# Layer-0 message table kept as one fp32 row per node instead of a three-way bf16 split, with the gather ring, one-hot tiles and segment-sum matmuls changed to match

A Trainium2 kernel in raw Bass, reviewed for correctness before it was run.

## The reference

~~~python
import numpy as np
import jax
import jax.numpy as jnp
def _softmax(x, axis=-1):
    return jax.nn.softmax(x, axis=axis)
def _gelu(x):
    return jax.nn.gelu(x, approximate=True)
def _silu(x):
    return jax.nn.silu(x)
def _sigmoid(x):
    return jax.nn.sigmoid(x)
def _layernorm(x, axis=-1, eps=1e-05):
    m = jnp.mean(x, axis=axis, keepdims=True)
    v = jnp.var(x, axis=axis, keepdims=True)
    return (x - m) / jnp.sqrt(v + eps)
def _scatter_add(tgt, idx, src, axis=0):
    return tgt.at[idx].add(src)
def _segment_sum(src, seg, n):
    return jax.ops.segment_sum(src, seg, n)
kernel_name = 'mk_gnn_preln_d2_gnn_r8_fc941c'
def setup_inputs(seed: int=0):
    np.random.seed(seed)
    _w = jnp.asarray
    def _rec_inputs():
        import jax
        import jax.numpy as jnp
        _gk = jax.random.key(seed)
        x = -0.0003713 + 1 * jax.random.normal(jax.random.fold_in(_gk, 1), (6250, 128), jnp.float32)
        src = jax.random.randint(jax.random.fold_in(_gk, 2), (200000,), 0, 6250, jnp.int32)
        dst = jnp.minimum((6250 * jax.random.uniform(jax.random.fold_in(_gk, 3), (200000,)) ** 2.0).astype(jnp.int32), 49999)
        _o = jnp.argsort(dst, stable=True)
        src = src[_o]
        dst = dst[_o]
        return (x, src, dst)
    x, src, dst = _rec_inputs()
    def _L0_gnn_setup():
        import jax, jax.numpy as jnp
        import numpy as np
        N = 12500
        E = 80000
        D = 128
        U = 128
        key = jax.random.key(seed)
        k1, k2, k3 = jax.random.split(key, 3)
        x = jax.random.normal(k1, (N, D), dtype=jnp.float32)
        edge_index = jax.random.randint(k2, (2, E), 0, N, dtype=jnp.int32)
        limit = np.sqrt(6.0 / (2 * D + U)).astype(np.float32)
        kernel = jax.random.uniform(k3, (2 * D, U), dtype=jnp.float32, minval=-limit, maxval=limit)
        bias = jnp.zeros((U,), dtype=jnp.float32)
        return {'x': x, 'edge_index': edge_index, 'kernel': kernel, 'bias': bias}
    _L0_gnn_all = _L0_gnn_setup()
    _L0_gnn_in = {k: v for k, v in _L0_gnn_all.items() if k in ('kernel', 'bias')}
    del _L0_gnn_all
    def _L1_gnn_setup():
        import jax, jax.numpy as jnp
        import numpy as np
        D_MODEL = 128
        N_HEADS = 8
        HEAD_DIM = D_MODEL // N_HEADS
        N_NODES = 6250
        N_EDGES = 80000
        key = jax.random.key(seed)
        ks = jax.random.split(key, 10)
        sd = 1.0 / np.sqrt(D_MODEL)
        return {'node_embeds': jax.random.normal(ks[0], (N_NODES, D_MODEL), dtype=jnp.float32), 'edge_index': jax.random.randint(ks[1], (2, N_EDGES), 0, N_NODES, dtype=jnp.int64), 'Wq': jax.random.uniform(ks[2], (D_MODEL, D_MODEL), jnp.float32, -sd, sd), 'bq': jax.random.uniform(ks[3], (D_MODEL,), jnp.float32, -sd, sd), 'Wk': jax.random.uniform(ks[4], (D_MODEL, D_MODEL), jnp.float32, -sd, sd), 'bk': jax.random.uniform(ks[5], (D_MODEL,), jnp.float32, -sd, sd), 'Wv': jax.random.uniform(ks[6], (D_MODEL, D_MODEL), jnp.float32, -sd, sd), 'bv': jax.random.uniform(ks[7], (D_MODEL,), jnp.float32, -sd, sd), 'gamma': jnp.ones((D_MODEL,), jnp.float32), 'beta': jnp.zeros((D_MODEL,), jnp.float32)}
    _L1_gnn_all = _L1_gnn_setup()
    _L1_gnn_in = {k: v for k, v in _L1_gnn_all.items() if k in ('Wq', 'bq', 'Wk', 'bk', 'Wv', 'bv', 'gamma', 'beta')}
    del _L1_gnn_all
    return {'x': x, 'src': src, 'dst': dst, 'L0_gnn_kernel': _L0_gnn_in['kernel'], 'L0_gnn_bias': _L0_gnn_in['bias'], 'L1_gnn_Wq': _L1_gnn_in['Wq'], 'L1_gnn_bq': _L1_gnn_in['bq'], 'L1_gnn_Wk': _L1_gnn_in['Wk'], 'L1_gnn_bk': _L1_gnn_in['bk'], 'L1_gnn_Wv': _L1_gnn_in['Wv'], 'L1_gnn_bv': _L1_gnn_in['bv'], 'L1_gnn_gamma': _L1_gnn_in['gamma'], 'L1_gnn_beta': _L1_gnn_in['beta']}
def reference(x, src, dst, L0_gnn_kernel, L0_gnn_bias, L1_gnn_Wq, L1_gnn_bq, L1_gnn_Wk, L1_gnn_bk, L1_gnn_Wv, L1_gnn_bv, L1_gnn_gamma, L1_gnn_beta):
    import jax
    import jax.numpy as jnp
    def _L0_gnn_ref(x, edge_index, kernel, bias):
        import jax, jax.numpy as jnp
        import numpy as np
        N = 12500
        E = 80000
        D = 128
        U = 128
        n = x.shape[0]
        e = edge_index.shape[1]
        self_idx = jnp.arange(n, dtype=edge_index.dtype)
        row = jnp.concatenate([edge_index[0], self_idx])
        col = jnp.concatenate([edge_index[1], self_idx])
        ew = jnp.concatenate([jnp.ones((e,), x.dtype), jnp.full((n,), 2.0, x.dtype)])
        msg = x[col] * ew[:, None]
        sums = jax.ops.segment_sum(msg, row, num_segments=n)
        cnt = jax.ops.segment_sum(jnp.ones_like(ew), row, num_segments=n)
        reduced = sums / jnp.maximum(cnt, 1.0)[:, None]
        h = jnp.concatenate([reduced, x], axis=1) @ kernel + bias
        return jax.nn.relu(h)
    def _L1_gnn_ref(node_embeds, edge_index, Wq, bq, Wk, bk, Wv, bv, gamma, beta):
        import jax, jax.numpy as jnp
        import numpy as np
        D_MODEL = 128
        N_HEADS = 8
        HEAD_DIM = D_MODEL // N_HEADS
        N_NODES = 6250
        N_EDGES = 80000
        num_nodes = node_embeds.shape[0]
        rows, cols = (edge_index[0], edge_index[1])
        src = node_embeds[rows]
        tgt = node_embeds[cols]
        q = (src @ Wq.T + bq).reshape(-1, N_HEADS, HEAD_DIM)
        k = (tgt @ Wk.T + bk).reshape(-1, N_HEADS, HEAD_DIM)
        v = (tgt @ Wv.T + bv).reshape(-1, N_HEADS, HEAD_DIM)
        att = jnp.einsum('ehd,ehd->eh', q, k) / jnp.sqrt(jnp.float32(HEAD_DIM))
        exp_att = jnp.exp(jnp.clip(att, -10.0, 10.0))
        att_sum = jax.ops.segment_sum(exp_att, rows, num_segments=num_nodes)
        att_norm = exp_att / (att_sum[rows] + 1e-08)
        weighted_v = (att_norm[..., None] * v).reshape(-1, D_MODEL)
        out = jax.ops.segment_sum(weighted_v, rows, num_segments=num_nodes)
        out = out + node_embeds
        mu = jnp.mean(out, axis=-1, keepdims=True)
        var = jnp.mean(jnp.square(out - mu), axis=-1, keepdims=True)
        out = (out - mu) * jax.lax.rsqrt(var + 1e-06) * gamma + beta
        return out
    edge_index = jnp.stack([src, dst])
    h = jnp.maximum(_layernorm(x, axis=-1), 0.0)
    x = x + _L0_gnn_ref(h, edge_index, L0_gnn_kernel, L0_gnn_bias)
    h = jnp.maximum(_layernorm(x, axis=-1), 0.0)
    x = x + _L1_gnn_ref(h, edge_index, L1_gnn_Wq, L1_gnn_bq, L1_gnn_Wk, L1_gnn_bk, L1_gnn_Wv, L1_gnn_bv, L1_gnn_gamma, L1_gnn_beta)
    return x
_drawn_inputs = setup_inputs
def setup_inputs(seed=0):
    import zlib
    import numpy as np
    out = dict(_drawn_inputs(seed))
    spreads = {'L0_gnn_bias': (0.0, 0.1), 'L1_gnn_gamma': (1.0, 0.2), 'L1_gnn_beta': (0.0, 0.1)}
    factors = {'L1_gnn_Wq': 7.647, 'L1_gnn_bq': 8.0, 'L1_gnn_Wk': 7.51, 'L1_gnn_bk': 8.0}
    for name, (base, spread) in spreads.items():
        noise = np.random.default_rng([zlib.crc32(name.encode()), seed]).standard_normal(out[name].shape)
        drawn = base * np.exp(spread * noise) if base else spread * noise
        out[name] = jnp.asarray(drawn.astype(out[name].dtype))
    for name, factor in factors.items():
        out[name] = (out[name] * factor).astype(out[name].dtype)
    return out
~~~

## The kernel before

This version passed the check below.

Parts that the change does not touch are left out, as marked.

~~~python
from contextlib import ExitStack
import numpy as np
import concourse.bass as bass
from concourse import mybir
P = 128
FP32 = mybir.dt.float32
BF16 = mybir.dt.bfloat16
FP16 = mybir.dt.float16
I32 = mybir.dt.int32
ALU = mybir.AluOpType
ACT = mybir.ActivationFunctionType
AX = mybir.AxisListType
N_NODES = 6250
N_EDGES = 200000
D = 128
HEADS = 8
HEAD_DIM = D // HEADS
W = D + HEADS
BINS = -(-N_NODES // P)
NODE_SLOTS = BINS * P
LAST_NODES = N_NODES - (BINS - 1) * P
FULL = N_EDGES // P
TAIL = N_EDGES - FULL * P
COLS = FULL + 2
PAD_SRC = (1 << 14) - 1
T = 122
CHUNKS = -(-COLS // T)
BLK = 8
JS = 16
RB = 4
RANK_GROUPS = -(-BINS // RB)
PB = 6
OB = 42
ROWLEN = RB * T
BIG = 32768
tiles_of = lambda k: min(T, COLS - k * T)
pieces = lambda n, m: [(a, min(a + m, n)) for a in range(0, n, m)]
G = 3
slot_tiles = lambda k: -(-(min((k + 1) * T * P, N_EDGES) - k * T * P) // P)
cuts0 = lambda k: slot_tiles(k) + BINS - 1
groups0 = lambda k: -(-cuts0(k) // G)
members = lambda k, g: min(G, cuts0(k) - g * G)
INC = G * groups0(0) + 2
RING0 = 64
OHR = 6
GLOT = 4
GSEMS = 18
LAG0 = 3
ROW = 3 * D + 2
W0 = D + 1
PAIRS = -(-BINS // 2)
LOT = 8
LOTS = -(-BINS // LOT)
TILES = (N_EDGES + BINS * (P - 1)) // P
RUN = T * P
CAPT = -(-(N_EDGES + RUN + P) // P)
LOCAL = P * P + RUN
RUN_LOT = 12
GROUPS = -(-TILES // G)
TT = 13
SLOT_TILES = TT * P
assert GROUPS * G <= SLOT_TILES and slot_tiles(0) + 1 <= P
assert SLOT_TILES - N_EDGES // P <= P
REGS = 24
RING1 = 8
LANES = 2
LAG1 = 4
NT = 4
NODE_STEPS = -(-BINS // NT)
# ... lines 70 to 76 left out
def build(nc, x, src, dst, k0, b0, wq, bq, wk, bk, wv, bv, gamma, beta, out):
    def sb(name, shape, dt):
        return nc.sbuf_tensor(name, shape, dt).__enter__()
    def sbp(phase, name, shape, dt):
        return phase.enter_context(nc.sbuf_tensor(name, shape, dt))
    def sem(name):
        return nc.semaphore(name).__enter__()
    def after(v, c, n=None):
        v.wait_ge(c.sem, c.n if n is None else n)
    dram = lambda name, shape, dt: nc.dram_tensor(name, shape, dt, kind="Internal").ap()
    local_d = dram("sorted_chunk", [2, LOCAL], I32)
    bins_d = dram("slots_by_bin", [(BINS * CAPT + P) * P], I32)
    base_d = dram("tile_bases", [2, 2, RANK_GROUPS * RB, T], FP16)
    bin_d = dram("bin_of_tile", [SLOT_TILES], I32)
    lane_d = dram("lane_of_slot", [SLOT_TILES * P], BF16)
    hk_d = dram("hk_table", [NODE_SLOTS, ROW], BF16)
    kv_d = dram("kv_table", [NODE_SLOTS, 2 * D], FP32)
    bank = [nc.psum_tensor(f"bank{i}", [P, 512], FP32).__enter__() for i in range(8)]
    ident = sb("ident", [P, P], FP32)
    identb = sb("identb", [P, P], BF16)
    iota1 = sb("iota1", [P, P], FP32)
    my_lane = sb("my_lane", [P, 1], FP32)
    stats = sb("stats", [P, BINS, 6], FP32)
    mv = sb("mv", [P, BINS, 2], FP32)
    rstd = sb("rstd", [P, BINS], FP32)
    nbias = sb("nbias", [P, BINS], FP32)
    k0_s = sb("k0_s", [P, 2, D], FP32)
    wn = sb("wn", [P, 3, D], FP32)
    wT = sb("wT", [P, 3, D], FP32)
    acc = sb("acc", [P, BINS, W], FP32)
    placed = ExitStack()
    vT = sbp(placed, "vT", [P, CHUNKS, P], FP32)
    nat_row = sbp(placed, "nat_row", [P, TT], I32)
    sorting = ExitStack()
    bin_b = sbp(sorting, "bin_b", [P, COLS], FP16)
    pcs = sbp(sorting, "pcs", [P, 2, COLS], FP16)
    lb = sbp(sorting, "lb", [P, CHUNKS, BINS + 1], FP32)
    ones_b = sbp(sorting, "ones_b", [P, P], FP16)
    earlier = sbp(sorting, "earlier", [P, P], FP16)
    rank_w = sbp(sorting, "rank_w", [P, P], FP16)
    sel = sbp(sorting, "sel", [2 * RANK_GROUPS, RANK_GROUPS, P], FP16)
    iota_b = sbp(sorting, "iota_b", [P, BINS, OB], FP16)
    iota_l = sbp(sorting, "iota_l", [P, P], FP16)
    tcol = sbp(sorting, "tcol", [P, 1], FP32)
    tcol_less = sbp(sorting, "tcol_less", [P, 1], FP32)
    tcol_b = sbp(sorting, "tcol_b", [P, 1], BF16)
    iota_i = sbp(sorting, "iota_i", [P, INC], FP32)
    iota_256 = sbp(sorting, "iota_256", [P, INC], FP32)
    bin_at = sbp(sorting, "bin_at", [P, BINS], FP32)
    tile_id = sbp(sorting, "tile_id", [P, TT], FP32)
    got = sbp(sorting, "got", [P, RING0, ROW], BF16)
    xs0 = got[:, :, :].rearrange("p a b -> p (a b)")[:, 0:2 * BINS * D].bitcast(FP32)\
        .rearrange("p (n f) -> p n f", f=D)
    s_zero = sem("s_zero")
    s_x = sem("s_x")
    quads = pieces(TT, 4)
    s_nat = [sem(f"s_nat{i}") for i in range(len(quads))]
    zeros = vT[:, :, :].rearrange("p a b -> p (a b)")
    zero_h = zeros[0:2 * RANK_GROUPS, 0:ROWLEN // 2].bitcast(FP16)
    with ExitStack() as phase:
        src_i = sbp(phase, "src_i", [P, COLS], I32)
        dst_e = sbp(phase, "dst_e", [P, COLS], I32)
        tmp_i = sbp(phase, "tmp_i", [P, COLS], I32)
        s_wl = sem("s_wl")
# ... lines 141 to 144 left out
        with nc.Block() as block:
            c_pool = Count(sem("s_const"))
            @block.sync
            def _(sp):
# ... lines 149 to 157 left out
                sp.dma_start(xs0[:, 0:BINS - 1, :],
                             x[0:head, :].rearrange("(n p) f -> p n f", p=P)).then_inc(s_x, 16)
                sp.dma_start(xs0[0:LAST_NODES, BINS - 1, :], x[head:N_NODES, :]).then_inc(s_x, 16)
            @block.scalar
            def _(a):
# ... lines 163 to 187 left out
            def _(v):
                c = Count(sem("s_v1"))
                v.memset(src_i[:, FULL:COLS], PAD_SRC).then_inc(s_pad, 1)
                v.memset(dst_e[:, FULL:COLS], 0).then_inc(s_pad, 1)
                v.memset(xs0[:, BINS - 1, :], 0.0).then_inc(s_xpad, 1)
                v.wait_ge(s_edge, 64)
                v.wait_ge(s_pad, 2)
# ... lines 195 to 211 left out
    with ExitStack() as phase:
# ... lines 213 to 245 left out
        te = table("te", [BINS - 1], FP32)
        cmp = table("cmp", [2, BINS - 1], FP32)
        cuts = table("cuts", [2], FP32)
        lohi = table("lohi", [2], FP32)
        since = table("since", [INC], FP32)
        pick = table("pick", [INC], BF16)
        binT = table("binT", [BLK, JS], BF16)
        negx = table("negx", [2, INC], FP32)
        slot_f = sbp(phase, "slot_f", [1, INC], I32)
        slot_row = sbp(phase, "slot_row", [1, 2, INC], I32)
        bin0_row = sbp(phase, "bin0_row", [1, 2, INC], I32)
        away = table("away", [2, G, P], BF16)
        oh0 = table("oh0", [OHR, G, P], BF16)
        hn = table("hn", [2, 2, D], FP32)
        hT = table("hT", [2, 2, P], FP32)
        rest = table("rest", [4, 2, D], FP32)
        hk3 = table("hk3", [2 * LOT, ROW], BF16)
        reach = oh[:, :, :, :].rearrange("p a b t -> p (a b t)").bitcast(FP32)[:, 0:TT * BINS]\
            .rearrange("p (n m) -> p n m", m=BINS)
        cum = table("cum", [BINS], FP32)
        nb = table("nb", [BINS], FP32)
        run_row = sbp(phase, "run_row", [1, 2, 2, BINS], I32)
        end_row = sbp(phase, "end_row", [1, BINS], I32)
        tl_i = table("tl_i", [BINS], I32)
        tl = table("tl", [BINS], FP32)
        tend = table("tend", [BINS], FP32)
        step_b = table("step_b", [BINS], FP32)
        ones_t = table("ones_t", [BINS], FP32)
        bt_f = table("bt_f", [TT], FP32)
        bt_i = table("bt_i", [TT], I32)
        moved = table("moved", [TT], FP32)
        s_more = sem("s_more")
        s_wT = sem("s_wT")
        s_wTr = sem("s_wTr")
        s_var0 = sem("s_var0")
        s_root0 = sem("s_root0")
        s_ln0 = sem("s_ln0")
        s_hn = sem("s_hn")
        s_tr0 = sem("s_tr0")
        s_hT0 = sem("s_hT0")
        s_hk = sem("s_hk")
        s_hi = sem("s_hi")
        s_rest = sem("s_rest")
        s_mid = sem("s_mid")
        s_lo = sem("s_lo")
        s_hkw = sem("s_hkw")
        s_oh = sem("s_oh")
        s_cnt = sem("s_cnt")
        s_cntb = sem("s_cntb")
        s_pre = sem("s_pre")
        s_nb = sem("s_nb")
        s_lb = sem("s_lb")
        s_lbr = sem("s_lbr")
        s_pread = sem("s_pread")
        s_base = sem("s_base")
        s_bw = [sem(f"s_bw{i}") for i in range(2)]
        s_row = [sem(f"s_row{i}") for i in range(2)]
# ... lines 303 to 335 left out
        added = [sum(cuts0(i) for i in range(k)) + g * G for k in range(CHUNKS) for g in range(groups0(k))]
        lots_of = lambda k: pieces(slot_tiles(k), GLOT)
        lot0 = [sum(len(lots_of(i)) for i in range(k)) for k in range(CHUNKS + 1)]
        lot_size = [b - a for k in range(CHUNKS) for a, b in lots_of(k)]
        arrived = lambda n: 16 * sum(lot_size[n % GSEMS:n + 1:GSEMS])
        last_use = lambda k, t: group0[k] + min((t + BINS - 1) // G, groups0(k) - 1)
        def where(tile):
            k = max(i for i in range(CHUNKS) if tile0[i] <= tile)
            return k, tile - tile0[k]
        step_at = lambda g, n: [i for i in range(n) if 1 + 3 * i // 2 == g]
        stage_at = lambda n, j: 1 + 3 * n // 2 + 2 * j
        turn_groups = lambda k: max(groups0(k - 1) if k else 0,
                                    stage_at(len(pieces(tiles_of(k), PB)), 4) if k < CHUNKS else 0)
        nodes = lambda u: range(2 * u, min(2 * u + 2, BINS))
        first_ranks = [(4 + i, bins_of[a:b]) for i, (a, b) in enumerate(pieces(RANK_GROUPS, 3))]
        NEXT = 4 + len(first_ranks)
        assert NEXT + step0[1] >= PAIRS + 5
        total0 = lambda u: bank[(5, 6, 7, 3)[u % 4]]
        with nc.Block() as block:
            @block.sync
            def _(sp):
                sp.wait_ge(s_zset, 1)
                for i in range(2):
                    sp.dma_start(base_d[i, :, :, :].rearrange("l (g b) t -> (l g) (b t)", b=RB), zero_h)\
                      .then_inc(s_zero, 16)
                for i in range(2):
                    sp.dma_start(local_d[i, P * P:LOCAL].rearrange("(p c) -> p c", c=P), zeros[0:T, 0:P].bitcast(I32))\
                      .then_inc(s_zero, 16)
                slots_at = bins_d.rearrange("(r c) -> r c", c=P)
                sp.dma_start(slots_at[BINS * CAPT:BINS * CAPT + P, :], zeros[:, 0:P].bitcast(I32)).then_inc(s_zero, 16)
                sp.wait_ge(s_zero, 16 * 5)
                def base_rows(k):
# ... lines 368 to 376 left out
                    sp.dma_start(rows[:, k % 2, :, :].rearrange("q b t -> q (b t)"),
                                 base_d[k % 2, :, :, :].rearrange("l (g b) t -> (l g) (b t)", b=RB))\
                      .then_inc(s_row[k % 2], 16)
                def numbers(row, top):
                    _, regs = nc.values_load_multi_w_load_instructions(
                        row, engines=[mybir.EngineType.SP], min_val=0, max_val=top,
# ... lines 383 to 411 left out
                    for i in range(b - a):
                        sp.dma_start(bins_d[bass.ds(to[i], P)], bins_d[BINS * CAPT * P:BINS * CAPT * P + P])\
                          .then_inc(s_end, 16)
                sp.wait_ge(s_btab, 1)
                with nc.allow_non_contiguous_dma("one tile's bin to a partition"):
                    sp.dma_start(bin_d.rearrange("(c p) -> p c", p=P), bt_i[:, :]).then_inc(s_bw2, 16)
                sp.wait_ge(s_bw2, 16)
            @block.gpsimd
            def _(g):
                c = Count(sem("s_gc"))
                iota = lambda t, **k: c.inc(g.iota(t, allow_small_or_imprecise_dtypes=True, **k))
                c.inc(g.memset(sel[:, :, :], 0.0))
                c.inc(g.memset(hk3[:, :, 3 * D:ROW], 0.0))
                iota(iota_i[:, :], pattern=[[1, INC]], base=0, channel_multiplier=0)
                iota(iota_256[:, :], pattern=[[256, INC]], base=0, channel_multiplier=0)
                after(g, c)
                c.inc(g.affine_select(out=sel[:, :, :], in_=sel[:, :, :], compare_op=ALU.not_equal,
                                      fill=128.0, base=0, pattern=[[-1, RANK_GROUPS], [0, P]],
                                      channel_multiplier=1))
                c.inc(g.memset(hk3[:, :, 3 * D:3 * D + 1], 1.0))
                after(g, c)
                c.inc(g.affine_select(out=sel[:, :, :], in_=sel[:, :, :], compare_op=ALU.not_equal,
                                      fill=1.0, base=-RANK_GROUPS, pattern=[[-1, RANK_GROUPS], [0, P]],
                                      channel_multiplier=1))
                c.inc(g.affine_select(out=rank_w[:, :], in_=earlier[:, :], compare_op=ALU.not_equal,
                                      fill=float(BIG), base=0, pattern=[[-1, P]], channel_multiplier=1))
                c.inc(g.tensor_copy(identb[:, :], ident[:, :]))
                c.inc(g.tensor_copy(tcol_b[:, :], tcol[:, :]))
                iota(bin_at[:, :], pattern=[[CAPT, BINS]], base=0, channel_multiplier=0)
                iota(tile_id[:, :], pattern=[[P, TT]], base=0, channel_multiplier=1)
                after(g, c)
                g.sem_inc(s_more, 1)
                def split_low(u):
                    m = len(nodes(u))
                    s = slice(2 * u % (2 * LOT), 2 * u % (2 * LOT) + m)
                    g.wait_ge(s_mid, u + 1)
                    g.tensor_tensor(out=hk3[:, s, 2 * D:3 * D], in0=rest[:, u % 4, 0:m, :], in1=hk3[:, s, D:2 * D],
                                    op=ALU.subtract).then_inc(s_lo, 1)
                hk_view = hk_d.rearrange("(n p) f -> p n f", p=P)
                for u in range(PAIRS):
                    split_low(u)
                    n1 = min(2 * (u + 1), BINS)
                    if n1 % LOT == 0 or n1 == BINS:
                        n0 = (n1 - 1) // LOT * LOT
                        m = n0 // LOT
                        g.wait_ge(s_lo, u + 1)
                        g.dma_start(hk_view[:, n0:n1, :], hk3[:, m % 2 * LOT:m % 2 * LOT + n1 - n0, :])\
                         .then_inc(s_hkw, 16)
                g.wait_ge(s_hkw, 16 * LOTS)
                for k in range(CHUNKS):
                    g.wait_ge(s_dst, k + 1)
                    for m, (a, b) in enumerate(lots_of(k)):
                        if tile0[k] + b - 1 >= RING0:
                            g.wait_ge(s_m0, last_use(*where(tile0[k] + b - 1 - RING0)) + 1)
                        for t in range(a, b):
                            g.indirect_dma_start(out=got[:, (tile0[k] + t) % RING0, :], out_offset=None, in_=hk_d,
                                                 in_offset=bass.IndirectOffsetOnAxis(dst0[:, k % 2, t:t + 1], 0))\
                             .then_inc(s_g[(lot0[k] + m) % GSEMS], 16)
                g.wait_ge(s_zero, 16 * 5)
# ... lines 471 to 480 left out
            def _(v):
# ... lines 482 to 508 left out
                def bases(k):
# ... lines 510 to 524 left out
                    v.tensor_copy(hl[:, k % 2, :, 0:m], hl_i[:, :, 0:m]).then_inc(s_base, 1)
                def ranks(k, lot):
                    m = tiles_of(k)
                    for b0, b1 in lot:
# ... lines 529 to 535 left out
                def digits(k):
# ... lines 537 to 541 left out
                    if k:
                        v.wait_ge(s_val, 2 * step0[k])
                    c.inc(v.tensor_scalar(out=pos_i[:, 0:m], in0=pos[:, 0:m], scalar1=float(-BIG), scalar2=None,
                                          op0=ALU.add))
# ... lines 546 to 563 left out
                def values(q):
# ... lines 565 to 572 left out
                    v.tensor_tensor(
                        out=val[:, q % 2, :, :, 0:b - a],
                        in0=pw[:, :, :, a:b].rearrange("p l w t -> p (l w) t").unsqueeze(2).to_broadcast(shape),
                        in1=oh_j[:, :, a:b].unsqueeze(1).to_broadcast(shape), op=ALU.mult).then_inc(s_val, 1)
                def slots(k):
                    v.wait_ge(s_low, k + 1)
                    after(v, c)
                    v.scalar_tensor_tensor(out=vv[:, :], in0=bank[4][:, P:2 * P], scalar=1024.0, in1=low[:, :],
                                           op0=ALU.mult, op1=ALU.add).then_inc(s_v, 1)
                    v.wait_ge(s_v, k + 1)
                    c.inc(v.tensor_copy(v_i[:, :], vv[:, :]))
# ... lines 584 to 667 left out
                def add(k, g):
# ... lines 669 to 671 left out
                        v.wait_ge(s_rows, k + 1)
                        n = min(REGS, cuts0(k) - i0)
                        _, regs[0] = nc.values_load_multi_w_load_instructions(
                            bin0_row[0:1, k % 2, i0:i0 + n], engines=[mybir.EngineType.DVE], min_val=0,
                            max_val=BINS - 1, skip_runtime_bounds_check_because="a count of 48 comparisons")
                    v.wait_ge(s_m0, u + 1)
                    for i in range(members(k, g)):
                        if u or i:
                            v.wait_ge(s_a0, added[u] + i)
                        o = acc[:, bass.ds(regs[0][(i0 + i) % REGS], 1), 0:W0].rearrange("p a b -> p (a b)")
                        v.tensor_tensor(out=o, in0=o, in1=total0(u)[:, i * W0:(i + 1) * W0], op=ALU.add)\
                         .then_inc(s_a0, 1)
                def split_rest(u):
                    m = len(nodes(u))
                    v.wait_ge(s_hi, u + 1)
                    if u >= 4:
                        v.wait_ge(s_lo, u - 3)
                    v.scalar_tensor_tensor(out=rest[:, u % 4, 0:m, :], in0=acc[:, 2 * u:2 * u + m, 0:D], scalar=0.5,
                                           in1=hk3[:, 2 * u % (2 * LOT):2 * u % (2 * LOT) + m, 0:D],
                                           op0=ALU.mult, op1=ALU.subtract).then_inc(s_rest, 1)
                def pair(u):
                    if 0 <= u - 3 < PAIRS:
                        split_rest(u - 3)
                def bin_tables():
                    v.wait_ge(s_rank, RANK_GROUPS * CHUNKS)
                    after(v, c)
                    v.tensor_tensor(out=end_row[:, :], in0=cum[0:1, :], in1=bin_at[0:1, :], op=ALU.add)\
                     .then_inc(s_ends, 1)
                    c.inc(v.tensor_scalar(out=tl_i[:, :], in0=cum[:, :], scalar1=float(P - 1), scalar2=None,
                                          op0=ALU.add))
                    c.inc(v.memset(ones_t[:, :], 1.0))
                    after(v, c)
                    c.inc(v.tensor_scalar(out=tl_i[:, :], in0=tl_i[:, :], scalar1=7, scalar2=None,
                                          op0=ALU.arith_shift_right))
                    after(v, c)
                    c.inc(v.tensor_copy(tl[:, :], tl_i[:, :]))
                    after(v, c)
                    c.inc(v.tensor_tensor_scan(out=tend[:, :], data0=ones_t[:, :], data1=tl[:, :], initial=0.0,
                                               op0=ALU.mult, op1=ALU.add))
                    c.inc(v.tensor_scalar(out=step_b[:, :], in0=tl[:, :], scalar1=-1.0, scalar2=float(CAPT),
                                          op0=ALU.mult, op1=ALU.add))
                    after(v, c)
                    shape = [P, TT, BINS]
# ... lines 715 to 736 left out
                     .then_inc(s_var0, 1)
                def scale():
                    v.wait_ge(s_root0, 1)
                    c.inc(v.reciprocal(out=rstd[:, :], in_=rstd[:, :]))
                    after(v, c)
                    v.scalar_tensor_tensor(out=nbias[:, :], in0=mv[:, :, 0], scalar=-1.0, in1=rstd[:, :],
                                           op0=ALU.mult, op1=ALU.mult).then_inc(s_ln0, 1)
                bins_one_hot(0)
                normalise()
                block_counts(0)
                scale()
                bases(0)
                for u in range(4):
                    pair(u)
                v.wait_ge(s_more, 1)
                for u, lot in first_ranks:
                    ranks(0, lot)
                    pair(u)
                digits(0)
                values(0)
                for i in range(step0[1]):
                    if i + 1 < step0[1]:
                        values(i + 1)
                    pair(NEXT + i)
                slots(0)
                incidences(0)
                runs(0)
                bins_one_hot(1)
                rows_of_slots(0)
                cut_rows(0)
                block_counts(1)
                bases(1)
                bins_one_hot(2)
                block_counts(2)
                bases(2)
                ranks(1, bins_of)
                digits(1)
                values(step0[1])
                groups = [(i, g) for i in range(CHUNKS) for g in range(groups0(i))]
                for k in range(1, CHUNKS + 1):
                    n = len(pieces(tiles_of(k), PB)) if k < CHUNKS else 0
                    for g in range(turn_groups(k)):
                        if g < groups0(k - 1) and group0[k - 1] + g >= LAG0:
# ... lines 780 to 809 left out
            def _(t):
# ... lines 811 to 833 left out
                def bins_of_slots(k):
# ... lines 835 to 838 left out
                    t.matmul(bank[2][:, 384:384 + P], at_tile[:, 1, :], ones_b[0:BINS, :], start=False, stop=True)\
                     .then_inc(s_bins, 1)
                def rank(k, lot):
                    m = tiles_of(k)
                    for b0, b1 in lot:
# ... lines 844 to 850 left out
                        t.matmul(o, sel[:, b0 // RB, :], rows[:, k % 2, 0:b1 - b0, 0:m],
                                 start=False, stop=True).then_inc(s_rank, 1)
                def place(q):
                    k, a, b = steps[q]
# ... lines 855 to 876 left out
                def sums(k, g):
                    i0 = g * G
                    u = group0[k] + g
                    if i0 % REGS == 0:
                        t.wait_ge(s_rows, k + 1)
                        n = min(REGS, cuts0(k) - i0)
                        _, regs[0] = nc.values_load_multi_w_load_instructions(
                            slot_row[0:1, k % 2, i0:i0 + n], engines=[mybir.EngineType.PE], min_val=0,
                            max_val=RING0 - 1, skip_runtime_bounds_check_because="masked to the ring's slots")
                    t.wait_ge(s_oh0, u + 1)
                    m = (g * G + G - 1) // GLOT
                    if m < len(lots_of(k)):
                        n = lot0[k] + m
                        t.wait_ge(s_g[n % GSEMS], arrived(n))
                    if u >= 4:
                        t.wait_ge(s_a0, added[u - 3])
                    for i in range(members(k, g)):
                        w = oh0[:, u % OHR, i, :]
                        o = total0(u)[:, i * W0:(i + 1) * W0]
                        s = bass.ds(regs[0][(i0 + i) % REGS], 1)
                        row = lambda a, b: got[:, s, a:b].rearrange("p a b -> p (a b)")
                        t.matmul(o, w, row(2 * D, 3 * D + 1), start=True, stop=False)
                        t.matmul(o[:, 0:D], w, row(D, 2 * D), start=False, stop=False)
                        ins = t.matmul(o[:, 0:D], w, row(0, D), start=False, stop=True)
                    ins.then_inc(s_m0, 1)
                def pair(u):
                    if u < PAIRS:
                        t.wait_ge(s_hn, u + 1)
                        if u >= 2:
                            t.wait_ge(s_hT0, u - 1)
                        for i in range(len(nodes(u))):
                            ins = t.transpose(bank[5 + u % 2 * 2][:, i * P:(i + 1) * P], hn[:, u % 2, i, :], ident[:, :])
                        ins.then_inc(s_tr0, 1)
                    if 0 <= u - 1 < PAIRS:
                        t.wait_ge(s_hT0, u)
                        t.wait_ge(s_hi, u - 1)
                        for i in range(len(nodes(u - 1))):
                            ins = t.matmul(bank[6][:, i * D:(i + 1) * D], hT[:, (u - 1) % 2, i, :], k0_s[:, 0, :],
                                           start=True, stop=True)
                        ins.then_inc(s_hk, 1)
                for i in range(3):
# ... lines 918 to 964 left out
            def _(a):
                def counts_down(k):
                    m = tiles_of(k)
                    a.wait_ge(s_cnt, k + 1)
                    a.wait_ge(s_pre, k)
                    a.activation(cnt_b[0:m, :], bank[2][0:m, 0:BINS], ACT.Copy).then_inc(s_cntb, 1)
                def low_half(k):
                    a.wait_ge(s_plc, step0[k + 1])
                    a.wait_ge(s_v, k)
                    a.activation(low[:, :], bank[4][:, 0:P], ACT.Copy).then_inc(s_low, 1)
                def keep(k):
                    a.wait_ge(s_vt, k + 1)
                    if k == 0:
                        a.wait_ge(s_zero, 16 * 5)
                    a.activation(vT[:, k, :].rearrange("p (j w) -> p w j", w=BLK),
                                 bank[2][:, 256:256 + P].rearrange("p (w j) -> p w j", j=JS), ACT.Copy).then_inc(s_vTs, 1)
                def hot(k, g):
                    u = group0[k] + g
# ... lines 983 to 992 left out
                    if u >= OHR:
                        a.wait_ge(s_m0, u - OHR + 1)
                    a.activation(oh0[:, u % OHR, :, :], away[:, u % 2, :, :], ACT.Relu, scale=-1.0, bias=1.0)\
                     .then_inc(s_oh0, 1)
                def pair(u):
                    if u < PAIRS:
# ... lines 999 to 1003 left out
                        ins.then_inc(s_hn, 1)
                    if 0 <= u - 1 < PAIRS:
                        w = u - 1
                        m = len(nodes(w))
                        a.wait_ge(s_tr0, w + 1)
                        if w >= 2:
                            a.wait_ge(s_hk, w - 1)
                        a.activation(hT[:, w % 2, 0:m, :],
                                     bank[5 + w % 2 * 2][:, 0:m * P].rearrange("p (a b) -> p a b", b=P),
                                     ACT.Copy).then_inc(s_hT0, 1)
                    if 0 <= u - 2 < PAIRS:
                        w = u - 2
                        m = len(nodes(w))
                        hk = bank[6][:, 0:m * D].rearrange("p (a b) -> p a b", b=D)
                        a.wait_ge(s_hk, w + 1)
                        if 2 * w % LOT == 0 and 2 * w >= 2 * LOT:
                            a.wait_ge(s_hkw, 16 * (2 * w // LOT - 1))
                        a.activation(acc[:, 2 * w:2 * w + m, 0:D], hk, ACT.Copy, scale=2.0)
                        a.activation(hk3[:, 2 * w % (2 * LOT):2 * w % (2 * LOT) + m, 0:D], hk, ACT.Copy)\
                         .then_inc(s_hi, 1)
                    if 0 <= u - 4 < PAIRS:
                        w = u - 4
                        m = len(nodes(w))
                        a.wait_ge(s_rest, w + 1)
                        a.activation(hk3[:, 2 * w % (2 * LOT):2 * w % (2 * LOT) + m, D:2 * D],
                                     rest[:, w % 4, 0:m, :], ACT.Copy).then_inc(s_mid, 1)
                a.wait_ge(s_wT, 1)
                a.activation(wT[:, :, :], bank[7][:, 0:3 * P].rearrange("p (a b) -> p a b", b=P), ACT.Copy)\
                 .then_inc(s_wTr, 1)
                counts_down(0)
                a.wait_ge(s_var0, 1)
                a.activation(rstd[:, :], rstd[:, :], ACT.Sqrt).then_inc(s_root0, 1)
                a.wait_ge(s_ln0, 1)
                for u in range(NEXT + step0[1]):
                    pair(u)
                low_half(0)
                keep(0)
                counts_down(1)
                counts_down(2)
                for k in range(1, CHUNKS + 1):
                    n = len(pieces(tiles_of(k), PB)) if k < CHUNKS else 0
                    for g in range(turn_groups(k)):
                        if g < groups0(k - 1):
# ... lines 1047 to 1068 left out
    with ExitStack() as phase:
# ... lines 1070 to 1107 left out
        with nc.Block() as block:
            @block.vector
            def _(v):
# ... lines 1111 to 1132 left out
                def scale(k):
# ... lines 1134 to 1136 left out
                    v.scalar_tensor_tensor(out=nbias[:, cut(k)], in0=mv[:, cut(k), 0], scalar=-1.0,
                                           in1=rstd[:, cut(k)], op0=ALU.mult, op1=ALU.mult).then_inc(s_ln1, 1)
                def add_bias(k):
                    if k == 0:
# ... lines 1141 to 1184 left out
            def _(g):
# ... lines 1186 to 1196 left out
                def take_rest(k):
                    g.wait_ge(s_qhi, k + 1)
                    g.tensor_tensor(out=left[:, k % 2, 0:nt(k), :], in0=qkv[:, k % 4, 0:nt(k), 0:D],
                                    in1=q3[:, cut(k), 0:D], op=ALU.subtract).then_inc(s_left, 1)
                def take_low(k):
                    g.wait_ge(s_qmid, k + 1)
# ... lines 1203 to 1258 left out
            def _(a):
                def first(k):
# ... lines 1261 to 1269 left out
                    if k >= 2:
                        a.wait_ge(s_own, k - 1)
                    a.activation(hT0[:, k % 2, 0:m * P], bank[7][:, 0:m * P], ACT.Copy).then_inc(s_e0, 1)
                def root(k):
                    a.wait_ge(s_var1, k + 1)
# ... lines 1275 to 1281 left out
                def copy_h(k):
                    m = nt(k) * P
                    a.wait_ge(s_t1, k + 1)
                    if k >= 2:
                        a.wait_ge(s_mm1, (k - 1) * NT)
                    a.activation(hT1[:, k % 2, 0:m], bank[k % 2][:, 0:m], ACT.Copy).then_inc(s_e1, 1)
                def high(k):
                    a.wait_ge(s_qkv, k * NT + nt(k))
                    a.activation(q3[:, cut(k), 0:D], qkv[:, k % 4, 0:nt(k), 0:D], ACT.Copy).then_inc(s_qhi, 1)
                def middle(k):
                    a.wait_ge(s_left, k + 1)
# ... lines 1293 to 1299 left out
            def _(sp):
                head = (BINS - 1) * P
                whole = x[0:head, :].rearrange("(n p) f -> p n f", p=P)
                for i, (p, q) in enumerate(x_pieces):
                    n0, n1 = p * NT, min(q * NT, BINS - 1)
                    sp.dma_start(xs[:, n0:n1, :], whole[:, n0:n1, :]).then_inc(s_x2[i], 16)
                    if i == 0:
                        sp.dma_start(b0_r[:, :], b0.rearrange("(a n) -> a n", a=1)).then_inc(s_wl2, 16)
# ... lines 1308 to 1322 left out
                for i in range(4):
                    sp.wait_ge(s_kvw[i], 16 * len(range(i, NODE_STEPS, 4)))
    by_head = lambda t: t.rearrange("p n (h d) -> p n h d", d=HEAD_DIM)
    with ExitStack() as phase:
# ... lines 1327 to 1351 left out
        with nc.Block() as block:
# ... lines 1353 to 1372 left out
            def _(v):
# ... lines 1374 to 1382 left out
                def product(u):
                    v.wait_ge(s_q, u + 1)
                    v.wait_ge(s_gk[u % RING1], 16 * G * (u // RING1 + 1))
                    v.tensor_tensor(out=prod[:, u % 2, :, :],
                                    in0=bank[1 + u % 3][:, 0:G * D].rearrange("p (g f) -> p g f", f=D),
                                    in1=kv[:, u % RING1, :, 0:D], op=ALU.mult).then_inc(s_prod, 1)
                def reduce(u):
                    v.wait_ge(s_prod, u + 1)
# ... lines 1391 to 1399 left out
                def weigh(u):
# ... lines 1401 to 1403 left out
                    v.tensor_tensor(out=by_head(wv_s[:, u % 4, :, 0:D]),
                                    in0=by_head(kv[:, u % RING1, :, D:2 * D]),
                                    in1=weight.unsqueeze(3).to_broadcast([P, G, HEADS, HEAD_DIM]),
                                    op=ALU.mult).then_inc(s_wgh, 1)
                regs = {}
                def add(u, i):
# ... lines 1410 to 1443 left out
            def _(a):
                a.activation(bank[7][:, 0:P], iota1[:, :], ACT.Copy).then_inc(s_i1, 1)
                def widen(u):
                    a.wait_ge(s_o1, u + 1)
                    if u >= 8:
                        a.wait_ge(s_s, u - 7)
                    a.activation(oh_f[:, u % 8, :, :], oh1[:, u % 4, :, :], ACT.Copy).then_inc(s_of, 1)
                def distance(u):
                    w = u // 2
# ... lines 1453 to 1516 left out
    with ExitStack() as phase:
# ... lines 1518 to 1525 left out
        with nc.Block() as block:
# ... lines 1527 to 1543 left out
            def _(v):
# ... lines 1545 to 1562 left out
                def scale(k):
# ... lines 1564 to 1566 left out
                    v.scalar_tensor_tensor(out=nbias[:, cut(k)], in0=mv[:, cut(k), 0], scalar=-1.0,
                                           in1=rstd[:, cut(k)], op0=ALU.mult, op1=ALU.mult).then_inc(s_ln2, 1)
                c.inc(v.reciprocal(out=rw[:, :, :], in_=acc[:, :, D:W]))
                after(v, c)
# ... lines 1571 to 1595 left out
_INS = ['x', 'src', 'dst', 'L0_gnn_kernel', 'L0_gnn_bias', 'L1_gnn_Wq', 'L1_gnn_bq', 'L1_gnn_Wk',
        'L1_gnn_bk', 'L1_gnn_Wv', 'L1_gnn_bv', 'L1_gnn_gamma', 'L1_gnn_beta']
def kernel(**inputs):
# ... lines 1599 to 1602 left out
    for name in _INS:
        a = np.ascontiguousarray(inputs[name])
        arrays[f"in_{name}"] = a
        args.append(nc.dram_tensor(f"in_{name}", a.shape, mybir.dt.from_np(a.dtype), kind="ExternalInput").ap())
    out = nc.dram_tensor("out", (N_NODES, D), FP32, kind="ExternalOutput").ap()
# ... lines 1608 to 1611 left out
~~~

## The change

The layer-0 neighbour table held each projected row as three bf16 parts plus a count column, so every segment sum took three bf16 matmuls. This version stores the row once in fp32 with the count column (`W0 = D + 1`), gathers fp32 rows and sums each member with a single fp32 matmul. The splitting work on the Vector, Scalar and GpSimd engines (`split_rest`, the middle copy, `split_low`) goes away. The table write-out now follows directly from the Scalar engine's copy of the product, and SBUF use and gather traffic fall.

~~~diff
--- before.py
+++ after.py
@@ -45,9 +45,8 @@
 OHR = 6
 GLOT = 4
 GSEMS = 18
 LAG0 = 3
-ROW = 3 * D + 2
 W0 = D + 1
 PAIRS = -(-BINS // 2)
 LOT = 8
 LOTS = -(-BINS // LOT)
@@ -88,9 +87,9 @@
     bins_d = dram("slots_by_bin", [(BINS * CAPT + P) * P], I32)
     base_d = dram("tile_bases", [2, 2, RANK_GROUPS * RB, T], FP16)
     bin_d = dram("bin_of_tile", [SLOT_TILES], I32)
     lane_d = dram("lane_of_slot", [SLOT_TILES * P], BF16)
-    hk_d = dram("hk_table", [NODE_SLOTS, ROW], BF16)
+    hk_d = dram("hk_table", [NODE_SLOTS, W0], FP32)
     kv_d = dram("kv_table", [NODE_SLOTS, 2 * D], FP32)
     bank = [nc.psum_tensor(f"bank{i}", [P, 512], FP32).__enter__() for i in range(8)]
     ident = sb("ident", [P, P], FP32)
     identb = sb("identb", [P, P], BF16)
@@ -123,10 +122,10 @@
     iota_i = sbp(sorting, "iota_i", [P, INC], FP32)
     iota_256 = sbp(sorting, "iota_256", [P, INC], FP32)
     bin_at = sbp(sorting, "bin_at", [P, BINS], FP32)
     tile_id = sbp(sorting, "tile_id", [P, TT], FP32)
-    got = sbp(sorting, "got", [P, RING0, ROW], BF16)
-    xs0 = got[:, :, :].rearrange("p a b -> p (a b)")[:, 0:2 * BINS * D].bitcast(FP32)\
+    got = sbp(sorting, "got", [P, RING0, W0], FP32)
+    xs0 = got[:, :, :].rearrange("p a b -> p (a b)")[:, 0:BINS * D]\
         .rearrange("p (n f) -> p n f", f=D)
     s_zero = sem("s_zero")
     s_x = sem("s_x")
     quads = pieces(TT, 4)
@@ -254,13 +253,12 @@
         slot_f = sbp(phase, "slot_f", [1, INC], I32)
         slot_row = sbp(phase, "slot_row", [1, 2, INC], I32)
         bin0_row = sbp(phase, "bin0_row", [1, 2, INC], I32)
         away = table("away", [2, G, P], BF16)
-        oh0 = table("oh0", [OHR, G, P], BF16)
+        oh0 = table("oh0", [OHR, G, P], FP32)
         hn = table("hn", [2, 2, D], FP32)
         hT = table("hT", [2, 2, P], FP32)
-        rest = table("rest", [4, 2, D], FP32)
-        hk3 = table("hk3", [2 * LOT, ROW], BF16)
+        hk1 = table("hk1", [2 * LOT, W0], FP32)
         reach = oh[:, :, :, :].rearrange("p a b t -> p (a b t)").bitcast(FP32)[:, 0:TT * BINS]\
             .rearrange("p (n m) -> p n m", m=BINS)
         cum = table("cum", [BINS], FP32)
         nb = table("nb", [BINS], FP32)
@@ -284,11 +282,8 @@
         s_tr0 = sem("s_tr0")
         s_hT0 = sem("s_hT0")
         s_hk = sem("s_hk")
         s_hi = sem("s_hi")
-        s_rest = sem("s_rest")
-        s_mid = sem("s_mid")
-        s_lo = sem("s_lo")
         s_hkw = sem("s_hkw")
         s_oh = sem("s_oh")
         s_cnt = sem("s_cnt")
         s_cntb = sem("s_cntb")
@@ -348,9 +343,9 @@
                                     stage_at(len(pieces(tiles_of(k), PB)), 4) if k < CHUNKS else 0)
         nodes = lambda u: range(2 * u, min(2 * u + 2, BINS))
         first_ranks = [(4 + i, bins_of[a:b]) for i, (a, b) in enumerate(pieces(RANK_GROUPS, 3))]
         NEXT = 4 + len(first_ranks)
-        assert NEXT + step0[1] >= PAIRS + 5
+        assert NEXT + step0[1] >= PAIRS + 3
         total0 = lambda u: bank[(5, 6, 7, 3)[u % 4]]
         with nc.Block() as block:
             @block.sync
             def _(sp):
@@ -420,16 +415,15 @@
             def _(g):
                 c = Count(sem("s_gc"))
                 iota = lambda t, **k: c.inc(g.iota(t, allow_small_or_imprecise_dtypes=True, **k))
                 c.inc(g.memset(sel[:, :, :], 0.0))
-                c.inc(g.memset(hk3[:, :, 3 * D:ROW], 0.0))
                 iota(iota_i[:, :], pattern=[[1, INC]], base=0, channel_multiplier=0)
                 iota(iota_256[:, :], pattern=[[256, INC]], base=0, channel_multiplier=0)
                 after(g, c)
                 c.inc(g.affine_select(out=sel[:, :, :], in_=sel[:, :, :], compare_op=ALU.not_equal,
                                       fill=128.0, base=0, pattern=[[-1, RANK_GROUPS], [0, P]],
                                       channel_multiplier=1))
-                c.inc(g.memset(hk3[:, :, 3 * D:3 * D + 1], 1.0))
+                c.inc(g.memset(hk1[:, :, D:W0], 1.0))
                 after(g, c)
                 c.inc(g.affine_select(out=sel[:, :, :], in_=sel[:, :, :], compare_op=ALU.not_equal,
                                       fill=1.0, base=-RANK_GROUPS, pattern=[[-1, RANK_GROUPS], [0, P]],
                                       channel_multiplier=1))
@@ -440,23 +434,16 @@
                 iota(bin_at[:, :], pattern=[[CAPT, BINS]], base=0, channel_multiplier=0)
                 iota(tile_id[:, :], pattern=[[P, TT]], base=0, channel_multiplier=1)
                 after(g, c)
                 g.sem_inc(s_more, 1)
-                def split_low(u):
-                    m = len(nodes(u))
-                    s = slice(2 * u % (2 * LOT), 2 * u % (2 * LOT) + m)
-                    g.wait_ge(s_mid, u + 1)
-                    g.tensor_tensor(out=hk3[:, s, 2 * D:3 * D], in0=rest[:, u % 4, 0:m, :], in1=hk3[:, s, D:2 * D],
-                                    op=ALU.subtract).then_inc(s_lo, 1)
                 hk_view = hk_d.rearrange("(n p) f -> p n f", p=P)
                 for u in range(PAIRS):
-                    split_low(u)
                     n1 = min(2 * (u + 1), BINS)
                     if n1 % LOT == 0 or n1 == BINS:
                         n0 = (n1 - 1) // LOT * LOT
                         m = n0 // LOT
-                        g.wait_ge(s_lo, u + 1)
-                        g.dma_start(hk_view[:, n0:n1, :], hk3[:, m % 2 * LOT:m % 2 * LOT + n1 - n0, :])\
+                        g.wait_ge(s_hi, u + 1)
+                        g.dma_start(hk_view[:, n0:n1, :], hk1[:, m % 2 * LOT:m % 2 * LOT + n1 - n0, :])\
                          .then_inc(s_hkw, 16)
                 g.wait_ge(s_hkw, 16 * LOTS)
                 for k in range(CHUNKS):
                     g.wait_ge(s_dst, k + 1)
@@ -680,19 +667,8 @@
                             v.wait_ge(s_a0, added[u] + i)
                         o = acc[:, bass.ds(regs[0][(i0 + i) % REGS], 1), 0:W0].rearrange("p a b -> p (a b)")
                         v.tensor_tensor(out=o, in0=o, in1=total0(u)[:, i * W0:(i + 1) * W0], op=ALU.add)\
                          .then_inc(s_a0, 1)
-                def split_rest(u):
-                    m = len(nodes(u))
-                    v.wait_ge(s_hi, u + 1)
-                    if u >= 4:
-                        v.wait_ge(s_lo, u - 3)
-                    v.scalar_tensor_tensor(out=rest[:, u % 4, 0:m, :], in0=acc[:, 2 * u:2 * u + m, 0:D], scalar=0.5,
-                                           in1=hk3[:, 2 * u % (2 * LOT):2 * u % (2 * LOT) + m, 0:D],
-                                           op0=ALU.mult, op1=ALU.subtract).then_inc(s_rest, 1)
-                def pair(u):
-                    if 0 <= u - 3 < PAIRS:
-                        split_rest(u - 3)
                 def bin_tables():
                     v.wait_ge(s_rank, RANK_GROUPS * CHUNKS)
                     after(v, c)
                     v.tensor_tensor(out=end_row[:, :], in0=cum[0:1, :], in1=bin_at[0:1, :], op=ALU.add)\
@@ -745,20 +721,16 @@
                 normalise()
                 block_counts(0)
                 scale()
                 bases(0)
-                for u in range(4):
-                    pair(u)
                 v.wait_ge(s_more, 1)
-                for u, lot in first_ranks:
+                for _, lot in first_ranks:
                     ranks(0, lot)
-                    pair(u)
                 digits(0)
                 values(0)
                 for i in range(step0[1]):
                     if i + 1 < step0[1]:
                         values(i + 1)
-                    pair(NEXT + i)
                 slots(0)
                 incidences(0)
                 runs(0)
                 bins_one_hot(1)
@@ -893,12 +865,9 @@
                     for i in range(members(k, g)):
                         w = oh0[:, u % OHR, i, :]
                         o = total0(u)[:, i * W0:(i + 1) * W0]
                         s = bass.ds(regs[0][(i0 + i) % REGS], 1)
-                        row = lambda a, b: got[:, s, a:b].rearrange("p a b -> p (a b)")
-                        t.matmul(o, w, row(2 * D, 3 * D + 1), start=True, stop=False)
-                        t.matmul(o[:, 0:D], w, row(D, 2 * D), start=False, stop=False)
-                        ins = t.matmul(o[:, 0:D], w, row(0, D), start=False, stop=True)
+                        ins = t.matmul(o, w, got[:, s, :].rearrange("p a b -> p (a b)"), start=True, stop=True)
                     ins.then_inc(s_m0, 1)
                 def pair(u):
                     if u < PAIRS:
                         t.wait_ge(s_hn, u + 1)
@@ -1018,16 +987,10 @@
                         a.wait_ge(s_hk, w + 1)
                         if 2 * w % LOT == 0 and 2 * w >= 2 * LOT:
                             a.wait_ge(s_hkw, 16 * (2 * w // LOT - 1))
                         a.activation(acc[:, 2 * w:2 * w + m, 0:D], hk, ACT.Copy, scale=2.0)
-                        a.activation(hk3[:, 2 * w % (2 * LOT):2 * w % (2 * LOT) + m, 0:D], hk, ACT.Copy)\
+                        a.activation(hk1[:, 2 * w % (2 * LOT):2 * w % (2 * LOT) + m, 0:D], hk, ACT.Copy)\
                          .then_inc(s_hi, 1)
-                    if 0 <= u - 4 < PAIRS:
-                        w = u - 4
-                        m = len(nodes(w))
-                        a.wait_ge(s_rest, w + 1)
-                        a.activation(hk3[:, 2 * w % (2 * LOT):2 * w % (2 * LOT) + m, D:2 * D],
-                                     rest[:, w % 4, 0:m, :], ACT.Copy).then_inc(s_mid, 1)
                 a.wait_ge(s_wT, 1)
                 a.activation(wT[:, :, :], bank[7][:, 0:3 * P].rearrange("p (a b) -> p a b", b=P), ACT.Copy)\
                  .then_inc(s_wTr, 1)
                 counts_down(0)
~~~

## The check

The check is the build for the chip, then a run in the instruction-level simulator with its race detector on. The run must end, and the outputs must be finite and agree with the reference within bounds. The ways it can end:

A. it passes
B. a data race: two accesses to the same memory (SBUF, PSUM or DRAM) that nothing orders, a PSUM bank conflict among them
C. a semaphore race: a wait that different increments can meet, or an increment or clear that is not ordered with a wait and can change what the wait sees
D. deadlock or hang: instructions wait on each other for ever, whether the build finds the cycle, the simulator stops, or the run times out
E. NaN or inf turns up in an output or on the way
F. wrong values: finite, but they differ from the reference by more than the check allows
G. a read of memory that was never written or still holds another tile's data, or an access out of bounds
H. the build refuses the kernel: no space, an operand or instruction that the hardware rules do not allow, or a check of the builder such as low-precision accumulation
I. the chip stops the program with an error

## The review, before the run

**Space and shapes.** `got` goes from 64·386·2 = 49408 to 64·129·4 = 33024 bytes per partition. `xs0` needs 49·128 = 6272 of the 8256 fp32 elements, and dropping the bitcast is right. `oh0` grows by 4608 bytes, while removing `rest` frees 4096 and `hk3` to `hk1` frees another 4096. Space is safe.

**Matmul.** Both operands are now fp32, as in the existing `hT` by `k0_s` product. Three members take 387 of 512 columns of one bank. Each is a one-matmul group with `start=True, stop=True`, so clearing the bank's written-bits costs no other group anything. The count column comes from `hk1[:, :, D:W0]`, set to 1.0 and waited on by `after(g, c)` before any write-out. Numerics are no worse than the split.

**Uninitialised reads.** Scalar writes columns 0:D and GpSimd writes column D. All 49 bins are written to `hk_d` before `g.wait_ge(s_hkw, 16 * LOTS)`, which waits for all seven DMAs. Safe.

**Orderings that ran through removed semaphores.**
- `acc` written by Scalar and later read by `add` is still ordered through `s_hi`, GpSimd, `s_hkw`, the gathers, `s_g`, PE and `s_m0`.
- Gathers overwriting `xs0` come after `s_hi` = 25, hence after every `hn`.
- Bank 6 reuse by `sums` follows the same chain.
- Vector loses waits, and `s_rest` increments that nothing waits for any more, so no cycle appears. The relaxed assertion, `PAIRS + 3`, still covers the last `u - 2` stage.

**The write-out ring `hk1` and `s_hkw`.** PAIRS = 25 and LOTS = 7. The ring has 16 bins, or two lots. DMA m writes pairs 4m to 4m+3 (the last one only pair 24) and is issued after `g.wait_ge(s_hi, u + 1)` with u = 3, 7, 11, 15, 19, 23, 24. All seven DMAs increment the one semaphore `s_hkw`, and GpSimd waits for none of them between issues.

Scalar reuses a half of the ring after `a.wait_ge(s_hkw, 16 * (2 * w // LOT - 1))`, at w = 8, 12, 16, 20, 24, for 16, 32, 48, 64, 80.

In the old version, DMA 1 needed `s_lo` = 8, hence `s_mid` = 8. That increment came from Scalar's stage `u - 4` at step u = 11. The wait for 16 sits in stage `u - 2` at step u = 10, where `s_mid` is only 6. DMA 1 therefore could not start before the wait passed, and only DMA 0 could supply the 16.

In the new version, DMA 1 needs `s_hi` = 8. Scalar gives that at step u = 9 (w = 7), before the wait at u = 10. DMA 0 and DMA 1 may both be in flight when Scalar waits for 16, and nothing orders their completions. DMA 1's increments can meet the wait while DMA 0 is still reading bins 0 to 7, which Scalar then overwrites. The same holds at w = 12 with DMA 2, at w = 16 with DMA 3, and so on.

The Trainium skill's DMA page says that two DMAs in flight on one semaphore can satisfy a count before the first has landed, and asks for one semaphore per in-flight slot. The same queue does not order them. Other rings of this kernel divide their semaphores: `GSEMS = 18` for the gathers, `s_bw` and `s_row` in pairs, four `s_kvw`.

By time, DMA 0 probably finishes before DMA 1 starts, since four pair steps lie between them, so values would likely be right. A race detector that works from ordering should still reject the wait. The remaining doubt is whether it treats DMAs of one GpSimd queue as completing in order.

**Least trusted place:** the Scalar wait on `s_hkw` against the earlier issue of the next lot's DMA.

A 19%, B 7%, C 66%, D 2%, E 1%, F 2%, G 1%, H 2%, I 0%.

Forecast: C.

## The result

The version failed with a semaphore race.

~~~text
SemaphoreRace: Activation (I-64522) waits for semaphore $124 s_hkw >= 16, which can be met by Pool (I-7007) (incremented it to 16) and also by Pool (I-7009) (incremented it to 32): on hardware the wait may pass after either.
~~~

## The repair

A later version passed the same check. Against the failing version:

~~~diff
--- before.py
+++ after.py
@@ -277,19 +277,19 @@
         s_wTr = sem("s_wTr")
         s_var0 = sem("s_var0")
         s_root0 = sem("s_root0")
         s_ln0 = sem("s_ln0")
         s_hn = sem("s_hn")
         s_tr0 = sem("s_tr0")
         s_hT0 = sem("s_hT0")
         s_hk = sem("s_hk")
         s_hi = sem("s_hi")
-        s_hkw = sem("s_hkw")
+        s_hkw = [sem(f"s_hkw{i}") for i in range(2)]
         s_oh = sem("s_oh")
         s_cnt = sem("s_cnt")
         s_cntb = sem("s_cntb")
         s_pre = sem("s_pre")
         s_nb = sem("s_nb")
         s_lb = sem("s_lb")
         s_lbr = sem("s_lbr")
         s_pread = sem("s_pread")
         s_base = sem("s_base")
@@ -437,20 +437,21 @@
                 g.sem_inc(s_more, 1)
                 hk_view = hk_d.rearrange("(n p) f -> p n f", p=P)
                 for u in range(PAIRS):
                     n1 = min(2 * (u + 1), BINS)
                     if n1 % LOT == 0 or n1 == BINS:
                         n0 = (n1 - 1) // LOT * LOT
                         m = n0 // LOT
                         g.wait_ge(s_hi, u + 1)
                         g.dma_start(hk_view[:, n0:n1, :], hk1[:, m % 2 * LOT:m % 2 * LOT + n1 - n0, :])\
-                         .then_inc(s_hkw, 16)
-                g.wait_ge(s_hkw, 16 * LOTS)
+                         .then_inc(s_hkw[m % 2], 16)
+                for i in range(2):
+                    g.wait_ge(s_hkw[i], 16 * len(range(i, LOTS, 2)))
                 for k in range(CHUNKS):
                     g.wait_ge(s_dst, k + 1)
                     for m, (a, b) in enumerate(lots_of(k)):
                         if tile0[k] + b - 1 >= RING0:
                             g.wait_ge(s_m0, last_use(*where(tile0[k] + b - 1 - RING0)) + 1)
                         for t in range(a, b):
                             g.indirect_dma_start(out=got[:, (tile0[k] + t) % RING0, :], out_offset=None, in_=hk_d,
                                                  in_offset=bass.IndirectOffsetOnAxis(dst0[:, k % 2, t:t + 1], 0))\
                              .then_inc(s_g[(lot0[k] + m) % GSEMS], 16)
@@ -980,19 +981,19 @@
                         a.activation(hT[:, w % 2, 0:m, :],
                                      bank[5 + w % 2 * 2][:, 0:m * P].rearrange("p (a b) -> p a b", b=P),
                                      ACT.Copy).then_inc(s_hT0, 1)
                     if 0 <= u - 2 < PAIRS:
                         w = u - 2
                         m = len(nodes(w))
                         hk = bank[6][:, 0:m * D].rearrange("p (a b) -> p a b", b=D)
                         a.wait_ge(s_hk, w + 1)
                         if 2 * w % LOT == 0 and 2 * w >= 2 * LOT:
-                            a.wait_ge(s_hkw, 16 * (2 * w // LOT - 1))
+                            a.wait_ge(s_hkw[2 * w // LOT % 2], 16 * (2 * w // LOT // 2))
                         a.activation(acc[:, 2 * w:2 * w + m, 0:D], hk, ACT.Copy, scale=2.0)
                         a.activation(hk1[:, 2 * w % (2 * LOT):2 * w % (2 * LOT) + m, 0:D], hk, ACT.Copy)\
                          .then_inc(s_hi, 1)
                 a.wait_ge(s_wT, 1)
                 a.activation(wT[:, :, :], bank[7][:, 0:3 * P].rearrange("p (a b) -> p a b", b=P), ACT.Copy)\
                  .then_inc(s_wTr, 1)
                 counts_down(0)
                 a.wait_ge(s_var0, 1)
                 a.activation(rstd[:, :], rstd[:, :], ACT.Sqrt).then_inc(s_root0, 1)
~~~

## Why

**The fault.** All seven table write-outs increment one semaphore, while the ring `hk1` has two halves of eight bins. GpSimd issues write-out m after `g.wait_ge(s_hi, u + 1)`, with u = 3, 7, 11, 15, 19, 23, 24. It waits for none of them until `g.wait_ge(s_hkw, 16 * LOTS)`. Scalar guards reuse of a half with `a.wait_ge(s_hkw, 16 * (2 * w // LOT - 1))`.

**The message, counted out.** The awaited value is 16 only at w = 8, so the reported wait is Scalar's guard before it writes bins 16 and 17 over the slots of bins 0 and 1. Only the write-out loop increments `s_hkw`, so the increments to 16 and to 32 belong to write-outs 0 and 1.

Write-out 1 needs `s_hi` = 8, which Scalar's stage `u - 2` gives at step u = 9 (w = 7). The wait stands in the same stage at step u = 10. When Scalar reaches it, write-out 1 may already be in flight beside write-out 0, and no line makes write-out 0 complete first. Either can therefore meet the wait. If write-out 1 meets it, Scalar may overwrite slots that write-out 0 is still reading.

By the same count the waits at w = 12, 16, 20 and 24 have the same weakness. The message names only the one for 16.

**What the change removed.** In the old version write-out 1 waited for `s_lo` = 8. GpSimd's `split_low(7)` needed `s_mid` = 8, which Scalar gave in stage `u - 4` at step u = 11. The wait for 16 stood at step u = 10. Write-out 1 could not start until the wait had passed, so only write-out 0 could meet it. Taking the release from `s_hi` moved it two Scalar steps earlier, to the near side of the wait.

**The repair.** Four edits form one change:
- `s_hkw` becomes two semaphores.
- The increment goes to `s_hkw[m % 2]`, one semaphore per half of the ring.
- Scalar waits on `s_hkw[2 * w // LOT % 2]` for `16 * (2 * w // LOT // 2)`.
- GpSimd's final wait is divided into 64 on the even one (four write-outs) and 48 on the odd one (three).

The first three remove the race. The fourth follows from the split; the old total of 112 needed every write-out and was never ambiguous.

| w | semaphore | count | write-outs it needs | next write-out on that semaphore needs |
|---|---|---|---|---|
| 8 | 0 | 16 | 0 | `s_hi` = 12 |
| 12 | 1 | 16 | 1 | `s_hi` = 16 |
| 16 | 0 | 32 | 0, 2 | `s_hi` = 20 |
| 20 | 1 | 32 | 1, 3 | `s_hi` = 24 |
| 24 | 0 | 48 | 0, 2, 4 | `s_hi` = 25 |

In each row the next write-out needs an `s_hi` value that Scalar gives only after passing that row's wait. Each semaphore therefore has at most one write-out in flight at a guard, and the guard names exactly the reader of the half about to be overwritten. This is a cure of the ordering, not a silencing of the check. The two halves still overlap as intended. The repair contains nothing unrelated.

**The rest of the change.** The fp32 rows, the single matmul per member and the fp32 one-hot tiles are untouched by the repair, and the later version passed, so they are not part of the failure.

**Not settled.** The evidence does not show whether the failing version would have given right values if allowed to continue, nor how long a write-out takes beside Scalar's four pair steps.

## On a chip

It could do harm. The Trainium skill's page "DMA: Bandwidth & Descriptors" says that two DMAs in flight on one semaphore can meet a count with the second one's early engine completions before the first has landed, and that nothing orders DMAs across the 16 engines; Scalar could then overwrite bins that write-out 0 is still reading on another engine, and wrong rows could reach `hk_d`. No chip run is shown, and four pair steps lie between the two releases, so how often it would happen is open.

## The review in hindsight

The review was right in letter and cause, and it named the very wait that the tool reports. The step that decided it was placing the release of write-out 1 and Scalar's wait on the same step counter, before and after the change: "Scalar gives that at step u = 9 (w = 7), before the wait at u = 10", against `s_mid` reaching 8 only at u = 11 in the old version. That showed a safety which no single line states and which vanished with the stage `u - 4`.

One remark has no time behind it, only a count of steps: "By time, DMA 0 probably finishes before DMA 1 starts". Neither a write-out's duration nor the length of a pair step was worked out. The forecast did not rest on it.

The doubt it kept, whether the detector treats DMAs of one GpSimd queue as completing in order, is answered by the message: it lets either increment meet the wait.

## What to carry to other kernels

When a change shortens a pipeline, for each semaphore that several DMAs share, find the step that releases each DMA and the step of each wait, before and after the change. A removed stage may have been the only thing that held the next DMA back until the wait had passed. For a ring that several DMAs read at once, and whose parts are reused before all of those DMAs have landed, check that each part which one DMA reads has its own semaphore, that the reuse wait is on that semaphore, and that the next DMA on it is released after that wait; the repaired version passed with one semaphore per half of the ring.
